# A change to a kernel

A Trainium2 kernel in Tile. Each change is traced through the code before it is run; then its result is given, and at the end why.

## The inputs

From the reference program:

~~~python
kernel_name = 'mk_sandwich_d2_jaxref_r8_d8c273'
~~~

The reference program's inputs, by name, type and shape:

~~~text
L0_attn_x: float32 [4, 1024, 128]
L0_attn_time_decay: float32 [128]
L0_attn_time_first: float32 [128]
L0_attn_time_shift: float32 [1, 1, 128]
L0_attn_Wk: float32 [128, 128]
L0_attn_Wv: float32 [128, 128]
L0_attn_Wr: float32 [128, 128]
L0_attn_Wck: float32 [512, 128]
L0_attn_Wcv: float32 [128, 512]
L0_attn_Wcr: float32 [128, 128]
L0_attn_ln1_w: float32 [128]
L0_attn_ln1_b: float32 [128]
L0_attn_ln2_w: float32 [128]
L0_attn_ln2_b: float32 [128]
L0_ffn_w_gate: float32 [16, 128]
L0_ffn_w1_e: float32 [16, 64, 128]
L0_ffn_w3_e: float32 [16, 64, 128]
L0_ffn_w2_e: float32 [16, 128, 64]
L0_ffn_w1_s: float32 [128, 128]
L0_ffn_w3_s: float32 [128, 128]
L0_ffn_w2_s: float32 [128, 128]
L1_attn_Wq: float32 [128, 128]
L1_attn_Wk: float32 [128, 128]
L1_attn_Wv: float32 [128, 128]
L1_attn_Wbeta: float32 [128, 32]
L1_attn_bbeta: float32 [32]
L1_attn_Wo: float32 [128, 128]
L1_attn_bo: float32 [128]
L1_attn_ln_gamma: float32 [128]
L1_attn_ln_beta: float32 [128]
L1_ffn_attn_norm_w: float32 [128]
L1_ffn_ffn_norm_w: float32 [128]
L1_ffn_wq: float32 [128, 128]
L1_ffn_wk: float32 [32, 128]
L1_ffn_wv: float32 [32, 128]
L1_ffn_wo: float32 [128, 128]
L1_ffn_gate_w: float32 [8, 128]
L1_ffn_expert_w: float32 [8, 128, 128]
~~~

## The kernel

This version passes the check below. Parts that the changes do not touch are left out, as marked.

~~~python
from collections import deque
from contextlib import ExitStack
import numpy as np
import concourse.bass as bass
import concourse.tile as tile
from concourse import mybir
from concourse.masks import make_causal_mask, make_identity
from concourse._compat import with_exitstack
FP = mybir.dt.float32
BF = mybir.dt.bfloat16
AF = mybir.ActivationFunctionType
ALU = mybir.AluOpType
AX = mybir.AxisListType
PSUM = bass.MemoryType.PSUM
P = 128
NB = 4
T = 1024
CH = 512
NH = T // CH
NBLK = T // P
# ... lines 21 to 25 left out
VI = {n: i for i, n in enumerate(VECS)}
def r3(ap, a):
    return ap.rearrange("p (a b) -> p a b", a=a)
@with_exitstack
def sandwich(ctx: ExitStack, tc: tile.TileContext, x, vecs, cmats, rope, wa, wb, wc, wd, out):
# ... lines 31 to 39 stand in the diff
    center, mean, selden = (cm[:, i * P : (i + 1) * P] for i in range(3))
    into = r3(cm[:, 3 * P :], 2)
# ... lines 42 to 46 left out
    xT = [const.tile([P, T], FP, name=f"xT{b}") for b in range(NB)]
    means = const.tile([P, NB, NBLK], FP, name="means")
# ... lines 49 to 57 left out
    wbt = pb.tile([P, 3 * 1024 + 3 * 128 + 16], FP, name="wbt")
# ... lines 59 to 68 left out
    eps5 = filled(1e-5, "eps5")
# ... lines 70 to 72 left out
    class Room:
        def __init__(self, pool, stage, bufs, sbuf=None, own=""):
            self.pool, self.stage, self.bufs, self.sbuf, self.own = pool, stage, bufs, sbuf, own
        def __call__(self, shape, name, dt=FP):
            return self.pool.tile(shape, dt, tag="mm" + self.stage, name=name, bufs=self.bufs)
        def scratch(self, tag, shape=(P, CH), bufs=2):
            return self.sbuf.tile(list(shape), FP, tag=tag + self.own, name=tag, bufs=bufs)
    def chunk(h):
        return slice(h * CH, (h + 1) * CH)
    def rstd(var, eps, scale=1.0, to=None):
        r = var if to is None else to
        nc.scalar.activation(r, var, AF.Ln, bias=eps, scale=scale)
        nc.scalar.activation(r, r, AF.Exp, scale=-0.5)
        return r
    def mean_square(pp, src, bias=0.0):
# ... lines 88 to 93 stand in the diff
        nc.scalar.activation(dst, dst, AF.Ln, bias=one)
        nc.scalar.activation(dst, dst, AF.Exp, scale=-1.0)
    def project(pp, lhsT, rhs, name):
        ps = pp([P, CH], name)
        nc.tensor.matmul(ps, lhsT=lhsT, rhs=rhs, start=True, stop=True)
        return ps
    def topk(vals, nb, n_e, k, restart, pool):
# ... lines 101 to 106 stand in the diff
        nc.vector.tensor_tensor(sel, vals, thr, op=ALU.is_gt)
# ... lines 108 to 113 stand in the diff
        flat = "p n e -> p (n e)"
        nc.vector.tensor_tensor_scan(
# ... lines 116 to 121 stand in the diff
        return sel
    def restarts(nb, n_e, pool, name):
# ... lines 124 to 127 left out
    def normalized(w, nb, n_e, plus, pool):
        s = pool.tile([P, nb, 1], FP, name="wsum")
        nc.vector.tensor_reduce(s, w, AX.X, ALU.add)
# ... lines 131 to 133 left out
        nc.vector.tensor_mul(w, w, s.to_broadcast([P, nb, n_e]))
    nfirst = const.tile([P, 1], FP, name="nfirst")
    nc.gpsimd.tensor_scalar_mul(nfirst, vec("time_first"), -1.0)
    def stage_a(b, pp):
# ... lines 138 to 141 left out
        x1 = buf("x1", (P, T))
        h2 = buf("h2", (P, T + 1))
# ... lines 144 to 152 left out
        def keep(t, which, h):
            if h + 1 < NH:
                nc.gpsimd.tensor_copy(carry[:, which : which + 1], t[:, CH : CH + 1])
        def sigmoid_steps(dst, src, plus=0.0):
            nc.vector.tensor_scalar(dst, src, plus, -41.0, ALU.add, ALU.max)
# ... lines 158 to 162 left out
        for h in range(NH):
# ... lines 164 to 172 left out
            pt = pp([P, CH], "x_t")
# ... lines 174 to 177 left out
            var = mean_square(pp, xT[b][:, c])
            yield
            rs = rstd(var, eps5, to=pp.scratch("rs"))
# ... lines 181 to 241 left out
            var = mean_square(pp, pc_)
            yield
            rs = rstd(var, eps5, to=pp.scratch("rs"))
# ... lines 245 to 250 left out
        for h in range(NH):
# ... lines 252 to 261 left out
            for j in range(4):
                kc = pa.tile([P, CH], FP, tag="kc", name="kc", bufs=4)
                nc.scalar.activation(kc, project(pp, wat[:, 3 + j, :], xx2, "kc_ps"), AF.Relu)
                nc.scalar.activation(kc, kc, AF.Square)
                kcs.append(kc)
# ... lines 267 to 270 left out
            yield from later_r
# ... lines 272 to 274 left out
            pc_ = project(pp, center, rc, "ln_c")
            var = mean_square(pp, pc_)
            yield
            rs = rstd(var, eps5, to=pp.scratch("rs"))
            yield
            nc.vector.tensor_mul(rc, pc_, rs)
            nc.gpsimd.tensor_add(xT[b][:, c], xT[b][:, c], rc)
            yield
    tri = pb.tile([P, 4, 4], FP, name="tri")
# ... lines 284 to 286 left out
    restart16 = restarts(NBLK, 16, pb, "restart16")
    w1 = r3(wbt[:, 0:1024], 8)
    w3 = r3(wbt[:, 1024:2048], 8)
    w2 = r3(wbt[:, 2048:3072], 8)
    w1s, w3s, w2s = (wbt[:, 3072 + i * P : 3072 + (i + 1) * P] for i in range(3))
    wgate = wbt[:, 3456:3472]
    def centered(w3d, n, pool, name):
        m = pool.tile([P, n, 1], FP, name=name, bufs=1)
        nc.vector.tensor_reduce(m, w3d, AX.X, ALU.add)
        nc.vector.tensor_scalar_mul(m, m, 1.0 / P)
        nc.gpsimd.tensor_sub(w3d, w3d, m.to_broadcast([P, n, P]))
    centered(w2, 8, pb, "w2mean")
    centered(w2s.unsqueeze(1), 1, pb, "w2smean")
    ready_b = {}
    def gates_b(b, pp):
# ... lines 302 to 311 stand in the diff
        for n in range(NBLK):
# ... lines 313 to 330 stand in the diff
        nc.vector.tensor_tensor(second, hi[:, :, 0], hi[:, :, 1], op=ALU.min)
        other = pb.tile([P, NBLK * 4], FP, name="other")
# ... lines 333 to 338 stand in the diff
        gt = pb.tile(shape, FP, name="gt")
        nc.vector.tensor_tensor(gt, theirs, mine, op=ALU.is_gt)
        ge = pb.tile(shape, FP, name="ge")
# ... lines 342 to 347 stand in the diff
        masked = pb.tile([P, NBLK, 16], FP, name="masked")
# ... lines 349 to 355 stand in the diff
        for h in range(NH):
# ... lines 357 to 404 stand in the diff
    wrot = const.tile([P, 2, P], FP, name="wrot", bufs=1)
    for i in range(2):
        src = wqk[i].rearrange("p (h a d) -> p h a d", a=2, d=4)
        dst = wrot[:, i, :].rearrange("p (h a d) -> p h a d", a=2, d=4)
        nc.gpsimd.tensor_copy(dst[:, :, 0, :], src[:, :, 1, :])
        nc.gpsimd.tensor_copy(dst[:, :, 1, :], src[:, :, 0, :])
    wbrep = const.tile([P, 2, P], FP, name="wbrep", bufs=1)
    for c in range(2):
        nc.gpsimd.tensor_copy(
            wbrep[:, c, :].rearrange("p (h d) -> p h d", d=8),
            wbeta[:, :, c : c + 1].to_broadcast([P, 16, 8]),
        )
    centered(wo_c.unsqueeze(1), 1, const, "womean")
# ... lines 418 to 420 left out
    with tc.tile_pool(name="pp0", bufs=1, space=PSUM) as pp0:
        for i, name in enumerate(("bo", "ln_beta")):
            ps = pp0.tile([P, 1], FP, name="less_ps", bufs=1)
            nc.tensor.matmul(ps, lhsT=center, rhs=vec(name), start=True, stop=True)
            nc.vector.tensor_copy(less[:, i : i + 1], ps)
    bo_c, beta_c = less[:, 0:1], less[:, 1:2]
    rope3 = rope.rearrange("p (a t) -> p a t", a=2)
    LAG = 8
# ... lines 429 to 442 stand in the diff
                return pc.tile([P, CH], FP, tag=f"st{i}", name=f"st{i}")
            tags = ["qs", "st0", "qs", "st1", "qs", "beta0", "qs", "st0", "qs", "st1", "beta1", "phi0"]
            tag = tags[own["n"] % len(tags)]
            own["n"] += 1
            return pc.tile([P, CH], FP, tag=tag, name=f"st{i}", bufs={"qs": 5, "st0": 2, "st1": 2}.get(tag, 1))
        behind_c = pc.tile([P, 2, 9], FP, tag="behind_c", name="behind_c")
        for h in range(NH):
            c = chunk(h)
            n2 = pc.tile([P, CH], FP, tag="n2", name="n2", bufs=1)
            if banks is None:
                phi = [pc.tile([P, CH], FP, tag=f"phi{i}", name=f"phi{i}", bufs=1) for i in range(2)]
                beta = [pc.tile([P, CH], FP, tag=f"beta{i}", name=f"beta{i}", bufs=1) for i in range(2)]
            else:
                phi = [
                    banks.tile([P, CH], FP, tag="q", name="q_phi"),
# ... lines 458 to 465 stand in the diff
            nc.vector.tensor_mul(n2, xT[b][:, c], rs)
            yield
            pv = project(pp, wv_c, n2, "v_ps")
            yield
            v = pc.tile([P, CH], FP, tag="o", name="v")
            nc.scalar.copy(v, pv)
            yield
            rows = dram.tile([P, CH], FP, tag="v", name="v_rows")
            nc.sync.dma_start(out=rows, in_=v)
            by_e = rows.rearrange("(h e) t -> e h t", e=8)
# ... lines 476 to 487 stand in the diff
                    pbt = beta[i]
                    nc.tensor.matmul(pbt, lhsT=wbrep[:, i, :], rhs=n2, start=True, stop=True)
                yield
                nc.gpsimd.tensor_add(u, u, w)
                nc.vector.tensor_scalar(beta[i], pbt, vec(f"bbeta{i}"), -41.0, ALU.add, ALU.max)
                yield
                nc.vector.tensor_scalar_min(w, u, 0.0)
                nc.scalar.activation(beta[i], beta[i], AF.Exp, scale=-1.0)
                nc.scalar.activation(beta[i], beta[i], AF.Ln, bias=one)
                yield
                nc.scalar.activation(w, w, AF.Exp)
                nc.scalar.activation(beta[i], beta[i], AF.Exp, scale=-1.0)
                yield
                nc.vector.scalar_tensor_tensor(phi[i], u, 0.0, w, op0=ALU.max, op1=ALU.add)
# ... lines 502 to 504 left out
            order = [8, 0, 1, 2, 3, 4, 5, 6, 7]
            values, kvs, sts, sums_e = {}, {8: k}, {}, {}
            def fetch(e):
                values[e] = pc.tile([P, CH], FP, tag="vrep", name="vrep", bufs=3)
                nc.sync.dma_start(out=values[e], in_=by_e[e].unsqueeze(1).to_broadcast([16, 8, CH]))
            def keyed(e):
                kvs[e] = pc.tile([P, CH], FP, tag="kv", name="kv")
                nc.gpsimd.tensor_mul(kvs[e], values.pop(e), k)
            def scan(e, i):
# ... lines 514 to 516 left out
                nc.vector.tensor_tensor_scan(
                    sts[e][i], beta[i], kvs[e], before if h else 0.0, op0=ALU.mult, op1=ALU.add,
                )
            def add(e):
                s0, s1 = sts.pop(e)
                if h + 1 < NH:
                    for i, st in enumerate((s0, s1)):
                        nc.scalar.copy(behind_c[:, i, e : e + 1], st[:, CH - 1 : CH])
                if banks is None:
                    sums_e[e] = [pc.tile([P, CH], FP, tag="qs", name="qs", bufs=5)]
                    nc.gpsimd.tensor_add(sums_e[e][0], s0, s1)
                else:
                    sums_e[e] = [s0, s1]
# ... lines 530 to 535 left out
            for n, e in enumerate(order + [None, None, None]):
# ... lines 537 to 545 left out
                if 1 <= n <= len(order):
                    add(order[n - 1])
                yield
                if 2 <= n <= len(order) + 1:
                    times_q(order[n - 2])
                yield
                if n == 3:
                    den = pp([P, CH], "den_ps")
                    parts = sums_e.pop(8)
                    for m, s_ in enumerate(parts):
                        nc.tensor.matmul(den, lhsT=selden, rhs=s_, start=(m == 0), stop=(m == len(parts) - 1))
                    yield
                    qz = pc.tile([P, CH], FP, tag="qz", name="qz", bufs=1)
                    nc.scalar.activation(qz, den, AF.Ln, bias=eps6)
                    nc.scalar.activation(qz, qz, AF.Exp, scale=-1.0)
                if n in ((7, 11) if banks is None else (6, 10)):
                    part = n // 8
                    pn = pp([P, CH], "num_ps")
                    four = [sums_e.pop(4 * part + e4) for e4 in range(4)]
                    for m in range(len(four[0])):
                        for e4 in range(4):
                            nc.tensor.matmul(
                                pn[32 * e4 : 32 * e4 + 32, :], lhsT=into[:, part, :], rhs=four[e4][m],
# ... lines 569 to 571 left out
                    o = pc.tile([P, CH], FP, tag="o", name="o")
                    nc.vector.tensor_mul(o, pn, qz)
                    os.append(o)
            yield
            po = pp([P, CH], "o_ps")
# ... lines 577 to 583 stand in the diff
            rs = rstd(var, eps5)
            yield
            nc.vector.tensor_mul(hh, hh, rs)
# ... lines 587 to 593 stand in the diff
            rs = rstd(var, eps5)
            yield
            nc.vector.tensor_mul(ho, ho, rs)
            yield
# ... lines 598 to 603 stand in the diff
    pp_c = ctx.enter_context(tc.tile_pool(name="pp1c", bufs=1, space=PSUM))
    banks_b, banks_a, banks_q = ExitStack(), ExitStack(), ExitStack()
    pp_b = banks_b.enter_context(tc.tile_pool(name="pp1b", bufs=1, space=PSUM))
    pp_a = banks_a.enter_context(tc.tile_pool(name="pp1a", bufs=1, space=PSUM))
    SIDE, BEHIND = 3, 12
    rooms_a = [Room(pp_a, "a", 3, pa, f"_{i}") for i in range(SIDE)]
    room_b = Room(pp_b, "b", 3, pb)
    running, waiting = [], list(range(NB))
    count = 0
    while running or waiting:
        if waiting and (len(running) == 0 or (len(running) < SIDE and count >= BEHIND)):
            b = waiting.pop(0)
            running.append(stage_a(b, rooms_a[b % SIDE]))
            count = 0
        running = [g for g in running if not next(g, True)]
        count += 1
    banks_a.close()
# ... lines 621 to 639 stand in the diff
    nc.gpsimd.tensor_copy(identb, ident)
    later = pk.tile([P, 4, P], BF, name="later")
# ... lines 642 to 644 left out
        nc.gpsimd.tensor_copy(later[:, k, :], m)
    wv_d, wo_d, wgate_d = wdt[:, 160:192], wdt[:, 192:320], wdt[:, 320:328]
# ... lines 647 to 659 stand in the diff
    moving = deque()
    now, due = [0], []
    def later_on(ticks, fn):
        due.append((now[0] + ticks, fn))
    def heads(b, h):
        c = chunk(h)
        if h == 0:
            vas[b] = pe.tile([P, NBLK, 4, 32], FP, tag="va", name="va")
# ... lines 668 to 674 stand in the diff
        n3 = n3s[b, h] = pe.tile([P, CH], FP, tag="n3", name="n3", bufs=4)
        a = pe.tile([P, CH], FP, tag="a", name="a", bufs=1)
        var = yield from mean_square_steps(room_f, xT[b][:, c])
        rs = rstd(var, eps5, to=room_f.scratch("rs"))
        both = rstd(var, eps11, scale=1.0 + 1e-6)
        yield
        nc.gpsimd.tensor_mul(n3, xT[b][:, c], rs)
# ... lines 682 to 701 stand in the diff
            nc.tensor.matmul(pv[:, j, :], lhsT=a[:, j * P : (j + 1) * P], rhs=wv_d, start=True, stop=True)
        yield
# ... lines 704 to 728 stand in the diff
        ms = pe.tile([P, 2, 16], FP, tag="ms", name="ms", bufs=3)
        def late(h0):
            sc = to_max([P, CH], "sm")
            view = r3(sc[:, : in_bank * n_s], in_bank)
# ... lines 733 to 739 stand in the diff
                view[:, :, n_s - P :], lhsT=identb, rhs=later[:, :in_bank, :], start=False, stop=True,
                skip_group_check=True,
            )
# ... lines 743 to 749 stand in the diff
            left = pe.tile([P, 16], FP, tag="ml", name="ml", bufs=3)
            top = ms[:, 0]
            if half:
# ... lines 753 to 757 left out
            def turned():
                pm = to_max([48, P], "m_ps", BF)
                nc.tensor.transpose(pm, mp.rearrange("p i h -> p (i h)"), identb)
                def kept():
                    mt = pe.tile([48, P], BF, tag="mt", name="mt", bufs=3)
                    nc.vector.tensor_copy(mt, pm)
                    def placed():
                        for k in range(3):
                            nc.sync.dma_start(
                                out=qr[KROWS + k : KROWS + k + 1, :, tb], in_=mt[16 * k : 16 * k + 16, :]
                            )
                    later_on(3, placed)
                later_on(1, kept)
            later_on(5, turned)
        units = [lambda h0=h0: late(h0) for h0 in range(0, 16, in_bank)]
        if half:
# ... lines 774 to 781 stand in the diff
                if (j, g) == (0, 0):
                    pavs[b, i] = pp([P, CH], "av")
                nc.tensor.matmul(
                    pavs[b, i][32 * g : 32 * g + 32, :], lhsT=va[:, j, g, :], rhs=pr, start=(j == 0), stop=(j == i),
                )
            if j == i:
                later_on(1, finish)
# ... lines 789 to 798 stand in the diff
                nc.gpsimd.affine_select(
                    out=every, in_=every, compare_op=ALU.is_ge, fill=0.0, base=0,
# ... lines 801 to 825 stand in the diff
        yield from wait_for_it()
        nc.scalar.activation(den, den, AF.Ln)
        nc.scalar.activation(den, den, AF.Exp, scale=-1.0)
        yield
        yield
        nc.gpsimd.tensor_mul(num, num, den)
# ... lines 832 to 838 stand in the diff
    def experts(b, h):
        yield from wait_for_it()
        yield from project_out(b, h)
# ... lines 842 to 860 stand in the diff
        yield
        nc.scalar.activation(lg, lg, AF.Exp)
        yield
        yield
        nc.vector.tensor_mul(sel, sel, lg)
        normalized(sel, 4, 8, 0.0, pd)
# ... lines 867 to 877 stand in the diff
        row = dram.tile([8, CH], FP, tag="row", name="row")
        nc.sync.dma_start(out=row, in_=comb)
# ... lines 880 to 912 stand in the diff
        yield
# ... lines 914 to 924 stand in the diff
        nc.sync.dma_start(
            out=out[b, h * CH : (h + 1) * CH, :].rearrange("(n p) c -> p n c", p=P), in_=last,
# ... lines 927 to 929 left out
    blocks = [(b, i) for b in range(NB) for i in range(NBLK)]
    def units_of(n):
        first = weighted(*blocks[n])
# ... lines 933 to 941 stand in the diff
            yield u
            while done < len(second) and (done + 1) * len(first) <= (k + 1) * len(second):
                yield second[done]
# ... lines 945 to 957 stand in the diff
    def advance():
        if next(coming, True):
            owed[0] = -1.0e9
    def tick():
        now[0] += 1
        while due and min(due, key=lambda d: d[0])[0] <= now[0]:
# ... lines 964 to 966 left out
        if moving and next(moving[0], True):
            moving.popleft()
        owed[0] += PER_TICK
        if owed[0] >= 1.0:
            owed[0] -= 1.0
            advance()
        owed[1] = min(owed[1] + PER_TICK_BEHIND, 1.0)
        if behind_it and owed[1] >= 1.0:
            owed[1] -= 1.0
            if next(behind_it[0], True):
# ... lines 977 to 1011 stand in the diff
        while held:
            held[0][0]()
            tick()
        while due or behind_it:
            tick()
def _constants():
# ... lines 1018 to 1026 left out
    freq = np.arange(T, dtype=np.float32)[:, None] * inv.astype(np.float32)[None, :]
    cos, sin = np.cos(freq).T, np.sin(freq).T
    rope = np.zeros((P, 2, T), np.float32)
# ... lines 1030 to 1033 left out
def _arrays(i):
# ... lines 1035 to 1045 left out
    def rows(w):
        return w.reshape(-1, P, w.shape[1]).transpose(1, 0, 2).reshape(P, -1)
    wa = [a[L0 + "Wk"].T, a[L0 + "Wv"].T, a[L0 + "Wr"].T, a[L0 + "Wck"].T, rows(a[L0 + "Wcv"].T), a[L0 + "Wcr"].T]
# ... lines 1049 to 1065 left out
def kernel(**inputs):
# ... lines 1067 to 1070 left out
    for name, a in _arrays(inputs).items():
        a = np.ascontiguousarray(a)
        arrays[f"in_{name}_dram"] = a
        args.append(nc.dram_tensor(f"in_{name}_dram", a.shape, mybir.dt.from_np(a.dtype), kind="ExternalInput").ap())
# ... lines 1075 to 1079 left out
~~~

## The check

Each version is built for the chip and then run in the instruction-level simulator with its race detector on. The run must end, and the outputs must be finite and agree with the reference within bounds. A version can fail by a data race, a semaphore race, a deadlock, NaN or inf, wrong values, a read of memory that it has not written, or a refusal by the build. The simulator fills memory that was never written with NaN and refuses most reads of bytes that still belong to an earlier tile. Tile gives a tile its slot at its first write; tiles of one tag take their slots in the order in which the code first writes them, while other ready work may be reordered; a deadlock over slots is found when the kernel is built.

## Change 1, to the kernel above

~~~diff
--- before.py
+++ after.py
@@ -31,9 +31,9 @@
     nc = tc.nc
     const = ctx.enter_context(tc.tile_pool(name="const", bufs=1))
     dram = ctx.enter_context(tc.tile_pool(name="dram", bufs=2, space=bass.MemoryType.DRAM))
-    for_a, for_b = ExitStack(), ExitStack()
+    for_a = ExitStack()
     pa = for_a.enter_context(tc.tile_pool(name="pa", bufs=1, side="left"))
-    pb = for_b.enter_context(tc.tile_pool(name="pb", bufs=1, side="right"))
+    pb = ctx.enter_context(tc.tile_pool(name="pb", bufs=1, side="right"))
     nc.scalar.preload_act_table_set("natural_log_exp_and_others")
     cm = const.tile([P, 3 * P + 64], FP, name="cm")
     nc.sync.dma_start(out=cm, in_=cmats)
@@ -88,6 +88,13 @@
         sq = pp.scratch("rs")
         nc.scalar.activation(sq, src, AF.Square, bias=bias)
         return project(pp, mean, sq, "ln_v")
+    def mean_square_steps(pp, src):
+        sq = pp.scratch("rs")
+        nc.scalar.activation(sq, src, AF.Square)
+        yield
+        ps = project(pp, mean, sq, "ln_v")
+        yield
+        return ps
     def sigmoid(dst, src, plus=0.0):
         nc.vector.tensor_scalar(dst, src, plus, -41.0, ALU.add, ALU.max)
         nc.scalar.activation(dst, dst, AF.Exp, scale=-1.0)
@@ -101,6 +108,7 @@
         v8 = pool.tile([P, nb, 8], FP, name="v8")
         for n in range(nb):
             nc.vector.max(out=v8[:, n, :], in_=vals[:, n, :])
+        yield
         shape = [P, nb, n_e]
         thr = v8[:, :, k - 1 : k].to_broadcast(shape)
         sel = pool.tile(shape, FP, name="sel")
@@ -108,6 +116,7 @@
         eq = pool.tile(shape, FP, name="eq")
         nc.vector.tensor_tensor(eq, vals, thr, op=ALU.is_equal)
         left = pool.tile([P, nb, 1], FP, name="left")
+        yield
         nc.vector.tensor_reduce(left, sel, AX.X, ALU.add)
         nc.vector.tensor_scalar(left, left, -1.0, float(k), ALU.mult, ALU.add)
         nth = pool.tile(shape, FP, name="nth")
@@ -116,6 +125,7 @@
             nth.rearrange(flat), restart.rearrange(flat), eq.rearrange(flat), 0.0,
             op0=ALU.mult, op1=ALU.add,
         )
+        yield
         nc.vector.tensor_tensor(nth, nth, left.to_broadcast(shape), op=ALU.is_le)
         nc.vector.tensor_mul(eq, eq, nth)
         nc.vector.tensor_add(sel, sel, eq)
@@ -302,10 +312,10 @@
         n1 = []
         ready_b[b] = n1, dram.tile([16, 8, T], FP, tag="rows", name="rows")
         for h in range(NH):
-            var = mean_square(pp, xT[b][:, chunk(h)])
-            yield
+            var = yield from mean_square_steps(pp, xT[b][:, chunk(h)])
             rs = rstd(var, eps5)
-            n1.append(pb.tile([P, CH], FP, tag="n1", name="n1", bufs=3))
+            yield
+            n1.append(pb.tile([P, CH], FP, tag="n1", name="n1", bufs=2))
             nc.vector.tensor_mul(n1[h], xT[b][:, chunk(h)], rs)
             yield
         pg = pp([P, NBLK, 16], "gate_ps")
@@ -313,18 +323,23 @@
             nc.tensor.matmul(
                 pg[:, n, :], lhsT=n1[n // 4][:, n % 4 * P : (n % 4 + 1) * P], rhs=wgate, start=True, stop=True
             )
-        yield
+            if n % 4 == 3:
+                yield
         s = pb.tile([P, NBLK, 16], FP, name="s")
         nc.vector.tensor_scalar_max(s, pg, -87.0)
+        yield
         nc.scalar.activation(s, s, AF.Exp, scale=-1.0)
+        yield
         nc.vector.tensor_scalar_add(s, s, 1.0)
         nc.vector.reciprocal(s, s)
+        yield
         pairs = s.rearrange("p n (a b) -> p (n a) b", b=2)
         hi = pb.tile([P, NBLK * 4, 2], FP, name="hi")
         lo = pb.tile([P, NBLK * 4, 2], FP, name="lo")
         flat = "p a b -> p (a b)"
         nc.vector.tensor_max(hi.rearrange(flat), pairs[:, :, 0], pairs[:, :, 1])
         nc.vector.tensor_tensor(lo.rearrange(flat), pairs[:, :, 0], pairs[:, :, 1], op=ALU.min)
+        yield
         best = pb.tile([P, NBLK * 4], FP, name="best")
         nc.vector.tensor_max(best, hi[:, :, 0], hi[:, :, 1])
         second = pb.tile([P, NBLK * 4], FP, name="second")
@@ -333,6 +348,7 @@
         nc.vector.tensor_max(other, lo[:, :, 0], lo[:, :, 1])
         nc.vector.tensor_max(second, second, other)
         nc.vector.tensor_add(best, best, second)
+        yield
         shape = [P, NBLK, 4, 4]
         mine = r3(best, NBLK).unsqueeze(3).to_broadcast(shape)
         theirs = r3(best, NBLK).unsqueeze(2).to_broadcast(shape)
@@ -342,6 +358,7 @@
         nc.vector.tensor_tensor(ge, theirs, mine, op=ALU.is_equal)
         nc.vector.tensor_mul(ge, ge, tri.unsqueeze(1).to_broadcast(shape))
         nc.vector.tensor_add(gt, gt, ge)
+        yield
         allowed = pb.tile([P, NBLK, 4], FP, name="allowed")
         nc.vector.tensor_reduce(allowed, gt, AX.X, ALU.add)
         nc.vector.tensor_single_scalar(allowed, allowed, 2.0, op=ALU.is_lt)
@@ -349,7 +366,8 @@
         m4 = masked.rearrange("p n (g e) -> p n g e", g=4)
         a4 = allowed.unsqueeze(3).to_broadcast(shape)
         nc.vector.tensor_mul(m4, s.rearrange("p n (g e) -> p n g e", g=4), a4)
-        sel = topk(masked, NBLK, 16, 4, restart16, pb)
+        sel = yield from topk(masked, NBLK, 16, 4, restart16, pb)
+        yield
         nc.vector.tensor_mul(sel, sel, s)
         normalized(sel, NBLK, 16, 1e-6, pb)
         yield
@@ -357,48 +375,60 @@
             pt = pp([16, CH], "comb_ps")
             for j in range(4):
                 nc.tensor.transpose(pt[:, j * P : (j + 1) * P], sel[:, h * 4 + j, :], ident)
-            comb = pb.tile([16, CH], FP, tag="comb", name="comb")
+            yield
+            comb = pb.tile([16, CH], FP, tag="gate", name="comb", bufs=3)
             nc.scalar.copy(comb, pt)
+            yield
             nc.sync.dma_start(
                 out=ready_b[b][1][:, :, chunk(h)], in_=comb.unsqueeze(1).to_broadcast([16, 8, CH])
             )
             yield
-    def stage_b(b, pp):
-        n1, rows = ready_b.pop(b)
-        pairs_of = rows.rearrange("(c e) k t -> c (e k) t", e=2)
-        for h in range(NH):
-            c = chunk(h)
-            py = pp([P, CH], "y_ps")
-            hid = []
-            def add_up(last):
-                w, a = hid.pop(0)
-                nc.tensor.matmul(py, lhsT=w, rhs=a, start=(w is w2s), stop=last)
-            for j in [8, 0, 1, 2, 3, 4, 5, 6, 7]:
-                shared = j == 8
-                pgate = project(pp, w1s if shared else w1[:, j, :], n1[h], "g_ps")
-                pup = project(pp, w3s if shared else w3[:, j, :], n1[h], "u_ps")
-                a = pb.tile([P, CH], FP, tag="hid", name="hid", bufs=4)
-                nc.vector.tensor_scalar_max(a, pgate, -41.0)
-                g = pb.tile([P, CH], FP, tag="g", name="g", bufs=2)
-                nc.scalar.activation(g, a, AF.Exp, scale=-1.0)
+    def gate_of(b, h, j):
+        gate = pb.tile([P, CH], FP, tag="gate", name="gate", bufs=3)
+        rows = ready_b[b][1].rearrange("(c e) k t -> c (e k) t", e=2)
+        nc.sync.dma_start(out=gate, in_=rows[j][:, chunk(h)].unsqueeze(1).to_broadcast([16, 8, CH]))
+        return gate
+    def stage_b(b, h, pp, bank_y):
+        n1, c = ready_b[b][0][h], chunk(h)
+        order = [8, 0, 1, 2, 3, 4, 5, 6, 7]
+        py = bank_y([P, CH], "y")
+        pgs, pups, acts, sigs = {}, {}, {}, {}
+        gates = {j: gate_of(b, h, j) for j in range(3)}
+        for n in range(len(order) + 3):
+            if n < len(order):
+                j = order[n]
+                pgs[n] = project(pp, w1s if j == 8 else w1[:, j, :], n1, "g_ps")
+            if n - 1 in acts:
+                g = sigs[n - 1] = pb.tile([P, CH], FP, tag="g", name="g", bufs=2)
+                nc.scalar.activation(g, acts[n - 1], AF.Exp, scale=-1.0)
                 nc.scalar.activation(g, g, AF.Ln, bias=one)
                 nc.scalar.activation(g, g, AF.Exp, scale=-1.0)
-                nc.vector.tensor_mul(a, pup, a)
-                if not shared:
-                    gate = pb.tile([P, CH], FP, tag="gate", name="gate", bufs=3)
-                    nc.sync.dma_start(out=gate, in_=pairs_of[j][:, c].unsqueeze(1).to_broadcast([16, 8, CH]))
-                    nc.gpsimd.tensor_mul(a, a, gate)
-                nc.vector.tensor_mul(a, a, g)
-                hid.append((w2s if shared else w2[:, j, :], a))
-                if len(hid) > 2:
-                    add_up(False)
-                yield
-            add_up(False)
-            add_up(True)
-            rs = rstd(mean_square(pp, py), eps5, to=pp.scratch("rs"))
-            nc.vector.tensor_mul(rs, py, rs)
-            nc.gpsimd.tensor_add(xT[b][:, c], xT[b][:, c], rs)
-            yield
+                nc.vector.tensor_mul(acts[n - 1], pups.pop(n - 1), acts[n - 1])
+            if n - 2 in sigs:
+                nc.vector.tensor_mul(acts[n - 2], acts[n - 2], sigs.pop(n - 2))
+            yield
+            if n < len(order):
+                acts[n] = pb.tile([P, CH], FP, tag="hid", name="hid", bufs=4)
+                nc.vector.tensor_scalar_max(acts[n], pgs.pop(n), -41.0)
+                pups[n] = project(pp, w3s if j == 8 else w3[:, j, :], n1, "u_ps")
+            if n >= 2 and n - 1 < len(order):
+                nc.gpsimd.tensor_mul(acts[n - 1], acts[n - 1], gates.pop(order[n - 1]))
+                if order[n - 1] + 3 < 8:
+                    gates[order[n - 1] + 3] = gate_of(b, h, order[n - 1] + 3)
+            if n >= 3:
+                j_ = order[n - 3]
+                nc.tensor.matmul(
+                    py, lhsT=w2s if j_ == 8 else w2[:, j_, :], rhs=acts.pop(n - 3),
+                    start=(n == 3), stop=(n - 3 == len(order) - 1),
+                )
+            yield
+        var = yield from mean_square_steps(pp, py)
+        rs = rstd(var, eps5, to=pp.scratch("rs"))
+        yield
+        nc.vector.tensor_mul(rs, py, rs)
+        yield
+        nc.gpsimd.tensor_add(xT[b][:, c], xT[b][:, c], rs)
+        yield
     wqk = [wct[:, i * P : (i + 1) * P] for i in range(2)]
     wv_c, wo_c = wct[:, 2 * P : 3 * P], wct[:, 3 * P : 4 * P]
     wbeta = wct[:, 4 * P :].rearrange("p (h c) -> p h c", c=2)
@@ -429,14 +459,7 @@
     def wait_for_it():
         for _ in range(LAG):
             yield
-    def mean_square_steps(pp, src):
-        sq = pp.scratch("rs")
-        nc.scalar.activation(sq, src, AF.Square)
-        yield
-        ps = project(pp, mean, sq, "ln_v")
-        yield
-        return ps
-    def stage_c(b, pp, banks=None):
+    def stage_c(b, pp, banks=None, then=None):
         own = {"n": 0}
         def state(i):
             if banks is None:
@@ -458,8 +481,9 @@
                     pc.tile([P, CH], FP, tag="phi1", name="phi1", bufs=1),
                 ]
                 beta = [banks.tile([P, CH], FP, tag=f"beta{i}", name=f"beta{i}_ps") for i in range(2)]
-            turn = pc.tile([P, 2, CH], FP, tag="turn", name="turn", bufs=1)
-            nc.sync.dma_start(out=turn, in_=rope3[:, :, c])
+            turn = [pc.tile([P, CH], FP, tag="vrep", name=f"turn{i}", bufs=3) for i in range(2)]
+            for i in range(2):
+                nc.sync.dma_start(out=turn[i], in_=rope3[:, i, c])
             var = yield from mean_square_steps(pp, xT[b][:, c])
             rs = rstd(var, eps5)
             yield
@@ -476,12 +500,12 @@
             for i in range(2):
                 straight = project(pp, wqk[i], n2, "qk_ps")
                 yield
-                u = pc.tile([P, CH], FP, tag="u", name="u", bufs=1)
-                w = pc.tile([P, CH], FP, tag="w", name="w", bufs=1)
-                nc.vector.tensor_mul(u, straight, turn[:, 0, :])
+                u = pc.tile([P, CH], FP, tag="kv", name="u")
+                w = pc.tile([P, CH], FP, tag="kv", name="w")
+                nc.vector.tensor_mul(u, straight, turn[0])
                 turned = project(pp, wrot[:, i, :], n2, "rot_ps")
                 yield
-                nc.vector.tensor_mul(w, turned, turn[:, 1, :])
+                nc.vector.tensor_mul(w, turned, turn[1])
                 if banks is None:
                     pbt = project(pp, wbrep[:, i, :], n2, "beta_ps")
                 else:
@@ -577,7 +601,7 @@
             for i in range(2):
                 nc.tensor.matmul(po, lhsT=wo_c, rhs=os[i], start=(i == 0), stop=(i == 1))
             yield
-            hh = pc.tile([P, CH], FP, tag="u", name="hh", bufs=1)
+            hh = pc.tile([P, CH], FP, tag="kv", name="hh")
             nc.vector.scalar_tensor_tensor(hh, po, bo_c, n2, op0=ALU.add, op1=ALU.add)
             yield
             var = yield from mean_square_steps(pp, hh)
@@ -587,7 +611,7 @@
             yield
             pg = project(pp, gcenter, hh, "g_ps")
             yield
-            ho = pc.tile([P, CH], FP, tag="w", name="ho", bufs=1)
+            ho = pc.tile([P, CH], FP, tag="kv", name="ho")
             nc.scalar.activation(ho, pg, AF.Identity, bias=beta_c)
             yield
             var = yield from mean_square_steps(pp, ho)
@@ -598,6 +622,8 @@
             yield
             nc.gpsimd.tensor_add(xT[b][:, c], xT[b][:, c], ho)
             yield
+            if then is not None:
+                yield from then(b, h)
     def whole(steps):
         for _ in steps:
             pass
@@ -621,19 +647,14 @@
     for_a.close()
     pc = ctx.enter_context(tc.tile_pool(name="pc", bufs=2, side="left", reuse_waits="tile"))
     room_c = Room(pp_c, "c", 2, pc)
-    def experts_b(b):
-        ahead = gates_b(b + 1, room_b) if b + 1 < NB else iter(())
-        for n, _ in enumerate(stage_b(b, room_b)):
-            if n in (3, 5) or 10 < n < 18:
-                next(ahead, None)
-        whole(ahead)
     pp_q = banks_q.enter_context(tc.tile_pool(name="pp1q", bufs=1, space=PSUM, reuse_waits="tile"))
     whole(gates_b(0, room_b))
-    experts_b(0)
+    for h in range(NH):
+        whole(stage_b(0, h, room_b, room_b))
     whole(stage_c(0, room_c, pp_q))
     pk = ctx.enter_context(tc.tile_pool(name="pk", bufs=1, side="left", reuse_waits="tile"))
     pe = ctx.enter_context(tc.tile_pool(name="pe", bufs=2, side="left", reuse_waits="tile"))
-    room_f = room_c
+    room_f, room_m = room_c, Room(pp_c, "c", 2, pb)
     wdt = pk.tile([P, 128 + 32 + 32 + 128 + 8], FP, name="wdt")
     nc.sync.dma_start(out=wdt, in_=wd[:, 0:328])
     identb = pk.tile([P, P], BF, name="identb")
@@ -647,13 +668,16 @@
     restart8 = restarts(4, 8, pk, "restart8")
     QSCALE = float(1.0 / np.sqrt(8).astype(np.float32))
     KROWS, ROWS = 72, 75
-    keys_r = [pk.tile([P, NH, 4, CH], BF, name=f"keys_r{i}") for i in range(2)]
+    keys_r = [pk.tile([P, 4, CH], BF, name=f"keys_r{i}") for i in range(3)]
     for kr in keys_r:
         nc.gpsimd.memset(kr[64:128], -1.0)
     def parts3(dst, src):
         nc.gpsimd.tensor_sub(src, src, dst[:, 0])
         nc.gpsimd.tensor_copy(dst[:, 1], src)
         nc.gpsimd.tensor_sub(dst[:, 2], src, dst[:, 1])
+    def keys_of(b, h):
+        return keys_r[(b * NH + h) % 3]
+    QT = 2 * P
     n3s, qrs, vas, drams, sums, pavs = {}, {}, {}, {}, {}, {}
     held = deque()
     behind_it = deque()
@@ -668,7 +692,7 @@
             nc.gpsimd.memset(vas[b], 0.0)
             nc.gpsimd.memset(vas[b][:, :, :, 8:9], 1.0)
             drams[b] = (
-                dram.tile([NH, 3, P, CH], BF, tag="dq", name="dq"),
+                dram.tile([T // QT, 3, P, QT], BF, tag="dq", name="dq"),
                 dram.tile([NH, 3, 32, CH], BF, tag="dk", name="dk"),
             )
         dq, dk = drams[b]
@@ -682,20 +706,22 @@
         nc.vector.scalar_tensor_tensor(a, xT[b][:, c], vec("attn_norm_w"), both, op0=ALU.mult, op1=ALU.mult)
         yield
         for w, n, scale, to, name in (
-            (wdt[:, 128:160], 32, 1.0, dk, "k"), (wdt[:, 0:128], P, QSCALE, dq, "q"),
+            (wdt[:, 128:160], 32, 1.0, [dk[h]], "k"), (wdt[:, 0:128], P, QSCALE, [dq[2 * h], dq[2 * h + 1]], "q"),
         ):
             ps = room_f([n, CH], name + "_ps")
             nc.tensor.matmul(ps, lhsT=w, rhs=a, start=True, stop=True)
             yield
             whole_ = pe.tile([n, CH], FP, tag="whole", name=name + "w", bufs=1)
-            part = pe.tile([n, 3, CH], BF, tag="part", name=name + "p", bufs=2)
+            part = pe.tile([n, 3, CH], BF, tag="part", name=name + "p", bufs=1)
             nc.scalar.activation(part[:, 0], ps, AF.Copy, scale=scale)
             nc.scalar.activation(whole_, ps, AF.Copy, scale=scale)
             yield
             parts3(part, whole_)
             yield
             yield
-            nc.sync.dma_start(out=to[h].rearrange("i p t -> p i t"), in_=part)
+            for n_, to_ in enumerate(to):
+                of_ = slice(n_ * CH // len(to), (n_ + 1) * CH // len(to))
+                nc.sync.dma_start(out=to_.rearrange("i p t -> p i t"), in_=part[:, :, of_])
             yield
         pv = room_f([P, 4, 32], "v_ps")
         for j in range(4):
@@ -704,25 +730,28 @@
         for j in range(4):
             nc.vector.tensor_copy(vas[b][:, h * 4 + j, :, 0:8], r3(pv[:, j, :], 4))
         yield
-    def spread(b, h):
-        dq, dk = drams[b]
-        kr = keys_r[b % 2]
-        qr = qrs[b, h] = pe.tile([P, 16, CH], BF, tag="qr", name="qr")
+    def spread_keys(b, h):
         for i in range(3):
             for j in range(3):
-                rows = slice(3 * i + j, KROWS, 9)
                 nc.sync.dma_start(
-                    out=kr[rows, h].rearrange("r g t -> r (g t)"),
-                    in_=dk[h, j].rearrange("(d g) t -> d (g t)", d=8),
+                    out=keys_of(b, h)[3 * i + j : KROWS : 9].rearrange("r g t -> r (g t)"),
+                    in_=drams[b][1][h, j].rearrange("(d g) t -> d (g t)", d=8),
                 )
+            yield
+    def spread_queries(b, n):
+        qr = qrs[b, n] = pe.tile([P, 16, QT], BF, tag="qr", name="qr", bufs=3)
+        for i in range(3):
+            for j in range(3):
                 nc.sync.dma_start(
-                    out=qr[rows].rearrange("r h t -> r (h t)"),
-                    in_=dq[h, i].rearrange("(d h) t -> d (h t)", d=8),
+                    out=qr[3 * i + j : KROWS : 9].rearrange("r h t -> r (h t)"),
+                    in_=drams[b][0][n, i].rearrange("(d h) t -> d (h t)", d=8),
                 )
-                yield
+                if j < 2:
+                    yield
+            yield
     def maxima(b, i):
-        qr, kr = qrs[b, i // 4], keys_r[b % 2]
-        tb = slice(i % 4 * P, (i % 4 + 1) * P)
+        qr = qrs[b, i // 2]
+        tb = slice(i % 2 * P, (i % 2 + 1) * P)
         half = i // 4
         n_s = (i % 4 + 1) * P
         in_bank = CH // n_s
@@ -733,7 +762,7 @@
             for k in range(in_bank):
                 h = h0 + k
                 nc.tensor.matmul(
-                    view[:, k, :], lhsT=qr[0:KROWS, h, tb], rhs=kr[0:KROWS, half, h // 4, 0:n_s],
+                    view[:, k, :], lhsT=qr[0:KROWS, h, tb], rhs=keys_of(b, half)[0:KROWS, h // 4, 0:n_s],
                     start=(k == 0), stop=False, skip_group_check=True,
                 )
             nc.tensor.matmul(
@@ -743,7 +772,9 @@
             nc.vector.tensor_reduce(ms[:, 0, h0 : h0 + in_bank], view, AX.X, ALU.max)
         def early(h):
             sc = to_max([P, CH], "sm")
-            nc.tensor.matmul(sc, lhsT=qr[0:KROWS, h, tb], rhs=kr[0:KROWS, 0, h // 4, :], start=True, stop=True)
+            nc.tensor.matmul(
+                sc, lhsT=qr[0:KROWS, h, tb], rhs=keys_of(b, 0)[0:KROWS, h // 4, :], start=True, stop=True
+            )
             nc.vector.tensor_reduce(ms[:, 1, h : h + 1], sc, AX.X, ALU.max)
         def rows():
             mp = pe.tile([P, 3, 16], BF, tag="mp", name="mp", bufs=3)
@@ -774,8 +805,9 @@
             units += [lambda h=h: early(h) for h in range(16)]
         return units + [rows]
     def weighted(b, i):
-        qr, kr, va = qrs[b, i // 4], keys_r[b % 2], vas[b]
-        tb = slice(i % 4 * P, (i % 4 + 1) * P)
+        qr, va = qrs[b, i // 2], vas[b]
+        tb = slice(i % 2 * P, (i % 2 + 1) * P)
+        ta = slice(i % 4 * P, (i % 4 + 1) * P)
         def products():
             for _ in range(4):
                 j, g, pr = held.popleft()[1:]
@@ -789,10 +821,10 @@
         def unit(j, g):
             sc = scores([P, CH], "sc")
             nc.tensor.matmul(
-                sc, lhsT=kr[0:ROWS, j // 4, g, j % 4 * P : (j % 4 + 1) * P], rhs=qr[0:ROWS, 4 * g : 4 * g + 4, tb],
+                sc, lhsT=keys_of(b, j // 4)[0:ROWS, g, j % 4 * P : (j % 4 + 1) * P], rhs=qr[0:ROWS, 4 * g : 4 * g + 4, tb],
                 start=True, stop=True,
             )
-            pr = pd.tile([P, CH], FP, tag="pr", name="pr", bufs=10)
+            pr = pd.tile([P, CH], FP, tag="pr", name="pr", bufs=9)
             nc.scalar.activation(pr, sc, AF.Exp)
             if j == i:
                 every = r3(pr, 4)
@@ -801,25 +833,25 @@
                     pattern=[[0, 4], [1, P]], channel_multiplier=-1,
                 )
             held.append((products, j, g, pr))
-            if len(held) > 7:
+            if len(held) > 6:
                 held[0][0]()
         def finish():
-            av = pd.tile([P, CH], FP, tag="avs", name="av_sb")
+            av = pd.tile([P, CH], FP, tag="avs", name="av_sb", bufs=1)
             nc.scalar.copy(av, pavs.pop((b, i)))
             if i % 4 == 0:
-                sums[b, i // 4] = dram.tile([4, 4, 9, CH], FP, tag="sums", name="sums")
+                sums[b, i // 4] = dram.tile([4, 4, 9, CH], FP, tag="sums", name="sums", bufs=4)
             to = sums[b, i // 4].rearrange("g r d t -> g d r t")
             def stored():
                 for g in range(4):
-                    nc.sync.dma_start(out=to[g][:, :, tb], in_=r3(av[32 * g : 32 * g + 9, :], 4))
+                    nc.sync.dma_start(out=to[g][:, :, ta], in_=r3(av[32 * g : 32 * g + 9, :], 4))
                 if i % 4 == 3:
                     behind_it.append(experts(b, i // 4))
             later_on(4, stored)
         return [lambda j=j, g=g: unit(j, g) for j in range(i + 1) for g in range(4)]
     def project_out(b, h):
         n3, of = n3s[b, h], sums.pop((b, h))
-        num = pd.tile([P, CH], FP, tag="share", name="num", bufs=3)
-        den = pd.tile([P, CH], FP, tag="every", name="den", bufs=4)
+        num = pb.tile([P, CH], FP, tag="hid", name="num", bufs=4)
+        den = pb.tile([P, CH], FP, tag="gate", name="den", bufs=3)
         heads_of = of.rearrange("g r d t -> (g r) d t")
         nc.sync.dma_start(out=den, in_=heads_of[:, 8:9].to_broadcast([16, 8, CH]))
         nc.sync.dma_start(out=num, in_=heads_of[:, 0:8])
@@ -832,7 +864,7 @@
         yield
         yield
         yield
-        po = room_f([P, CH], "wo_ps")
+        po = room_m([P, CH], "wo_ps")
         nc.tensor.matmul(po, lhsT=wo_d, rhs=num, start=True, stop=True)
         nc.vector.tensor_add(n3, po, n3)
         yield
@@ -842,19 +874,19 @@
         c = chunk(h)
         hT = n3s[b, h]
         n4 = pd.tile([P, CH], FP, tag="n4", name="n4", bufs=1)
-        var = yield from mean_square_steps(room_f, hT)
+        var = yield from mean_square_steps(room_m, hT)
         rs = rstd(var, eps6)
         yield
         nc.vector.scalar_tensor_tensor(n4, hT, vec("ffn_norm_w"), rs, op0=ALU.mult, op1=ALU.mult)
         yield
-        pg = room_f([P, 4, 8], "gate_ps")
+        pg = room_m([P, 4, 8], "gate_ps")
         for n in range(4):
             nc.tensor.matmul(pg[:, n, :], lhsT=n4[:, n * P : (n + 1) * P], rhs=wgate_d, start=True, stop=True)
         yield
         lg = pd.tile([P, 4, 8], FP, name="lg")
         nc.vector.tensor_copy(lg, pg)
         yield
-        sel = topk(lg, 4, 8, 2, restart8, pd)
+        sel = yield from topk(lg, 4, 8, 2, restart8, pd)
         top = pd.tile([P, 4, 1], FP, name="top")
         nc.vector.tensor_reduce(top, lg, AX.X, ALU.max)
         nc.vector.tensor_sub(lg, lg, top.to_broadcast([P, 4, 8]))
@@ -867,11 +899,11 @@
         yield
         yield
         yield
-        pt = room_f([8, CH], "comb_ps")
+        pt = room_m([8, CH], "comb_ps")
         for n in range(4):
             nc.tensor.transpose(pt[:, n * P : (n + 1) * P], sel[:, n, :], ident)
         yield
-        comb = pd.tile([8, CH], FP, tag="last", name="comb", bufs=1)
+        comb = pb.tile([8, CH], FP, tag="gate", name="comb", bufs=3)
         nc.scalar.copy(comb, pt)
         yield
         yield
@@ -880,33 +912,33 @@
         yield
         gates = []
         def spread_gate():
-            every = pd.tile([P, CH], FP, tag="every", name="every", bufs=4)
+            every = pb.tile([P, CH], FP, tag="gate", name="every", bufs=3)
             nc.sync.dma_start(out=every, in_=row[len(gates)].partition_broadcast(P))
             gates.append(every)
-        for e in range(4):
+        for e in range(3):
             spread_gate()
         yield from wait_for_it()
-        y = room_f([P, CH], "y")
+        y = room_y([P, CH], "y")
         nc.tensor.matmul(y, lhsT=center, rhs=hT, start=True, stop=False)
         shares = []
         def weigh():
-            shares.append(pd.tile([P, CH], FP, tag="share", name="share", bufs=3))
+            shares.append(pb.tile([P, CH], FP, tag="hid", name="share", bufs=4))
             nc.gpsimd.tensor_mul(shares[-1], n4, gates[len(shares) - 1])
-        weigh()
-        yield
-        weigh()
-        yield
+        for _ in range(2):
+            weigh()
+            spread_gate()
+            yield
         for e in range(8):
-            if 1 <= e < 5:
-                spread_gate()
             if e < 6:
                 weigh()
+            if len(gates) < 8:
+                spread_gate()
             yield
             nc.tensor.matmul(y, lhsT=wexp[:, e, :], rhs=shares[e], start=False, stop=(e == 7))
             yield
         nc.scalar.copy(n4, y)
         yield
-        var = yield from mean_square_steps(room_f, n4)
+        var = yield from mean_square_steps(room_m, n4)
         rs = rstd(var, eps5)
         yield
         nc.vector.tensor_mul(n4, n4, rs)
@@ -914,11 +946,11 @@
         nc.gpsimd.tensor_add(n4, n4, xT[b][:, c])
         yield
         yield
-        px = room_f([P, 4, P], "x_t")
+        px = room_m([P, 4, P], "x_t")
         for j in range(4):
             nc.tensor.transpose(px[:, j, :], n4[:, j * P : (j + 1) * P], ident)
         yield
-        last = pd.tile([P, 4, P], FP, tag="last", name="last", bufs=1)
+        last = pb.tile([P, 4, P], FP, tag="g", name="last", bufs=2)
         nc.vector.tensor_add(last, px, means[:, b, h * 4 : h * 4 + 4].unsqueeze(2).to_broadcast([P, 4, P]))
         for _ in range(4):
             yield
@@ -933,9 +965,9 @@
         second = []
         if n + AHEAD < len(blocks):
             b, i = blocks[n + AHEAD]
-            assert (b, i // 4) in qrs
             while moving:
                 whole(moving.popleft())
+            assert (b, i // 2) in qrs
             second = maxima(b, i)
         done = 0
         for k, u in enumerate(first):
@@ -945,13 +977,18 @@
                 done += 1
         yield from second[done:]
     ready = set()
+    def headed(b, h):
+        yield from heads(b, h)
+        ready.add((b, h))
     def front():
         for b in range(1, NB):
-            if b >= 2:
-                yield from stage_c(b, room_f)
-            for h in range(NH):
-                yield from heads(b, h)
-                ready.add((b, h))
+            yield from stage_c(b, room_f, then=headed)
+    def experts16(b):
+        if b not in ready_b:
+            yield from gates_b(b, room_m)
+        for h in range(NH):
+            if (b, h) not in ready_16:
+                yield from stage_b(b, h, room_m, room_y)
     coming = front()
     PER_TICK, PER_TICK_BEHIND = 0.5, 0.85
     owed = [0.0, 0.0]
@@ -977,35 +1014,47 @@
                 behind_it.popleft()
     for h in range(NH):
         whole(heads(0, h))
-        whole(spread(0, h))
-    for b in range(1, NB):
-        experts_b(b)
-    whole(stage_c(1, room_c, pp_q))
+        whole(spread_keys(0, h))
+        for n in range(2 - h):
+            whole(spread_queries(0, n + 2 * h))
+    ready_16 = {(1, 0)}
+    whole(gates_b(1, room_b))
+    whole(stage_b(1, 0, room_b, room_b))
     banks_q.close()
     banks_b.close()
-    for_b.close()
     pd = ctx.enter_context(tc.tile_pool(name="pd", bufs=2, side="right", reuse_waits="tile"))
-    pm, ps, pav = (
-        ctx.enter_context(tc.tile_pool(name="pp2" + n, bufs=1, space=PSUM, reuse_waits="tile")) for n in "msd"
+    pm, ps, pav, py_ = (
+        ctx.enter_context(tc.tile_pool(name="pp2" + n, bufs=1, space=PSUM, reuse_waits="tile")) for n in "msdy"
     )
-    to_max, scores, pp = Room(pm, "m", 3), Room(ps, "s", 2), Room(pav, "d", 1)
+    to_max, scores, pp, room_y = Room(pm, "m", 2), Room(ps, "s", 2), Room(pav, "d", 1), Room(py_, "y", 1)
     wexp = pd.tile([P, 8, P], FP, name="wexp", bufs=1)
     nc.sync.dma_start(out=wexp, in_=wd[:, 328:].rearrange("p (e o) -> p e o", e=8))
     centered(wexp, 8, pd, "wmean")
     with tc.manual_schedule():
+        for b in (1, 2):
+            behind_it.append(experts16(b))
         for n in range(AHEAD):
             for u in maxima(*blocks[n]):
                 u()
                 tick()
         for n, (b, i) in enumerate(blocks):
-            if i == 0 and b:
-                while (b, 1) not in ready:
+            if i == 0:
+                while (b, 1) not in ready and b:
                     advance()
-                later_on(8, lambda b=b: moving.append(spread(b, 1)))
+                if b:
+                    later_on(6, lambda b=b: moving.append(spread_keys(b, 1)))
+                    later_on(6, lambda b=b: moving.append(spread_queries(b, 2)))
+            if i == 2:
+                later_on(4, lambda b=b: moving.append(spread_queries(b, 3)))
             if i == 5 and b + 1 < NB:
                 while (b + 1, 0) not in ready:
                     advance()
-                moving.append(spread(b + 1, 0))
+                moving.append(spread_keys(b + 1, 0))
+                moving.append(spread_queries(b + 1, 0))
+            if i == 6 and b + 3 < NB:
+                behind_it.append(experts16(b + 3))
+            if i == 6 and b + 1 < NB:
+                later_on(4, lambda b=b: moving.append(spread_queries(b + 1, 1)))
             for u in units_of(n):
                 u()
                 tick()
~~~

### Trace

**1. The diff, in order.**
- `pb` moves from `for_b` to `ctx`, so it stays on the right side to the end; `pd` now sits beside it.
- `mean_square_steps` moves up; `topk` becomes a generator.
- `gates_b` gains yields; tag `n1` goes 3 to 2; `comb` takes tag `gate`.
- `stage_b` handles one half `h` as a software pipeline, with its accumulator from `bank_y`.
- `stage_c` gains `then`; `turn` takes tag `vrep`, and `u`, `w`, `hh`, `ho` take `kv`.
- `keys_r` becomes three half-length tiles; `qr` holds 256 queries with 3 bufs; `dq` is split in quarters; `spread` is split in two.
- `project_out` and `experts` move to `pb` tags and `room_m`, `room_y`; `pr` 9, `avs` 1, `sums` 4, `part` 1.
- The driver runs `experts16` from `behind_it` and all of `stage_c(1..3)` from `front`; PSUM becomes m 2, s 2, d 1, y 1.

**2. Names and generators.** Both printed callers of `topk` use `yield from`. `mean_square_steps` is defined before `gates_b` is first driven. `ready_16` is bound before `experts16` first runs, and `room_y` before the `with`. `experts16(1)` finds 1 in `ready_b` and skips (1,0).

**3. PSUM banks.** Before the final phase: c 2, b 3, and the q pool. `banks_q` then `banks_b` close, the reverse of opening. Then c 2 + m 2 + s 2 + d 1 + y 1 = 8 banks. With `to_max` at 2, is a third live tile possible? `pm` lives from `turned` to `kept`, one tick, and each `sm` is read in its own unit, so two suffice.

**4. `stage_b` loop.** n=0: `pgs[0]`, `acts[0]`, `pups[0]`. n=1: sigmoid and product of 0; `acts[1]`. n=2: `acts[0]` times its sigmoid, `acts[1]` times gate 0, gate 3 fetched. n=3: matmul of 0 with `start`. n=9: `acts[8]` meets `pups[8]` and gate 7. n=10: its sigmoid. n=11: matmul of 8 with `stop`. Gates 0–7 are each popped once, after three prefetches. `hid`: at n the tiles n, n-1, n-2, n-3 live, four of four. `g`: two of two. The factors are those of the old code.

**5. Slots in `room_b`.** `py` is first written at n=3. From then `py`, `pups[n-1]` and `pgs[n]` are three of three; the old loop also held `py` through 18 projections. It fits.

**6. Slots of `mmc` in the mixed phase.** Can front hold one tile across a yield while `stage_b` needs two? Yes: `pgs[n]` is written before `pups.pop(n - 1)` is read. With `straight` held by front that makes three wants on two banks. Does it lock? The matmul of `pgs[n]` waits; the reader of `pups[n-1]` is a VectorE product that needs only `acts[n-1]` and the first of three ScalarE activations, none of which needs `pgs[n]`. Each engine has its own stream, so the product goes ahead and releases the bank. PE stalls for a while, with no cycle.

**7. Order of `xT` updates.** Must `stage_b(1,1)` be emitted before `stage_c(1)` half 1? It has about 29 steps at 0.85 a tick, some 35 ticks. The forced `advance` first comes at (0,5), after roughly 60 weighted units and as many maxima or more, and only runs to (1,0). Unforced, front makes 0.5 step a tick and half 0 plus heads takes over 60 steps. Half 1 therefore starts later. `experts16(2)` is near 85 steps, emitted by about tick 140; `stage_c(2)` starts near block (1,0), about tick 300. `experts16(3)`, appended at (0,6), follows `experts(0,0)` and ends near tick 350, far ahead of `stage_c(3)` near 590.

**8. Keys.** (b,h) uses tile (2b+h)%3: 0,1,2,0,1,2,0,1. (1,1) rewrites tile 0 after block (1,0) begins; the last reads of (0,0) are in (0,7), already emitted. (2,0) rewrites tile 1 at (1,5), last read in (0,7). (2,1) rewrites tile 2 in (2,0), last read in (1,7). The -1 rows start at 64 and the key DMAs cover rows below 72, leaving 72–74 at -1.

**9. Queries.** The prologue writes quarters 0, 1, 2. (0,3) is written four ticks into block 2, over quarter 0, whose blocks 0 and 1 are emitted. (1,0) comes at block 5 over quarter 1; (1,1) in block 6 over quarter 2, blocks 4–5; (1,2) in (1,0). The old assertion preceded the draining of `moving`, with `spread` appended at i == 5, so passing code implies `AHEAD` ≤ 2. Maxima (0,6) are asked for at block 4, (1,0) at 6, (1,2) at (1,0), (1,4) at (1,2): each after its append, and `moving` is drained before the assertion.

**10. Shapes.** `dq[n, i]` is [128,256] viewed as 8 rows of 16×256, matching `qr[3i+j:72:9]`. `dk[h, j]` gives 8 rows of 4×512, matching a key tile. `part[:, :, of_]` is [128,3,256]. `ta` keeps the half-wide column for `sums`.

**11. Shared `pb` tags.** Only `behind_it[0]` runs, so `experts16` and `experts` do not interleave. In `experts`, each `spread_gate` beyond three follows a `weigh` that frees a slot; shares peak at three of four. `n1` with two suffices since `gates_b(b+1)` follows both halves of b.

**12. `stage_c` tags.** `turn` is last read at i=1, before any printed fetch can run. `u`, `w` are two of two and end with `phi[i]`; `hh`, `ho` come after the scans. Lines 502 to 504, which define `k`, are left out.

**13. `pr`, `avs`, `n3`.** `held` peaks at seven of nine. Finishes are at least four ticks apart and each store was queued earlier. `heads(2,0)` needs `experts(0,0)` gone: about tick 250 against 450.

**14. Space.** `pb` beside `pd` costs tens of KiB; tags were merged and `pr`, `part`, `avs` trimmed. Many tiles are in left-out lines, so the sum cannot be formed.

**15. Forecast.** No printed line gives a fault. The riskiest new access is the read of `xT[1]` by front while `experts16(1)` updates it; pacing plus `while (b + 1, 0) not in ready` keeps it after the update. Residual risks are SBUF space and the shared c banks. The version is expected to pass.

Verdict before the run: it passes the check (chance of passing: 75 in 100).

### Result

The version deadlocked.

~~~text
DeadlockException: Deadlock detected!
Tile n3_7778 (needed by I-7789, InstTensorTensor from kernel.py::705) is waiting for a slot of tag 'n3' (without tag= or offset=, a tile's tag is its name) of pool 'pe' (bufs=4); all of that tag's slots are held by n3_2185, n3_3978, n3_5227, n3_6596.
Tile qp_7804 (needed by I-7805, InstActivation from kernel.py::716) is waiting for a slot of tag 'part' of pool 'pe' (bufs=1); all of that tag's slots are held by kp_7794.
If the tiles on a line above must be live at the same time, raise bufs= for their tag or give some of them another tag.
  line 1125, in kernel: with tile.TileContext(nc) as tc:
~~~

## Trying a fix

Step 13 clears `n3` only for `heads(2,0)`. The tag has four buffers, and the number gaps suggest that n3_7778 is (2,1) and n3_2185 is (0,1), whose last reader stands in `experts(0,1)`. The steps count 0.85 per tick, but `min(owed[1] + PER_TICK_BEHIND, 1.0)` goes 0, 0.85, 1.0, 0: one step in two ticks. The appended `experts16` generators bring roughly 111 steps before `experts(0,0)` and 83 before `experts(0,1)`. At one half per tick, that last one ends near tick 730, while front is forced to (2,1) near 620. The Pool instruction I-7789 then waits for a release emitted behind it. The `part` line likely follows: kp_7794 has readers on Pool behind I-7789. A repair must deliver the pace that step 7 assumed. Lifting the cap does so for every later `n3` too; moving one append would not.

~~~diff
--- before.py
+++ after.py
@@ -1008,5 +1008,5 @@
             owed[0] -= 1.0
             advance()
-        owed[1] = min(owed[1] + PER_TICK_BEHIND, 1.0)
+        owed[1] = min(owed[1] + PER_TICK_BEHIND, 2.0)
         if behind_it and owed[1] >= 1.0:
             owed[1] -= 1.0
~~~

A step is taken whenever the credit reaches 1.0, so the sum before it stays below 2.0 and 0.85 per tick is kept. `experts(0,1)` then ends near tick 440, before `heads(2,1)` near 620; `experts(1,0)` and `experts(1,1)` end near 550 and 730, before `heads(3,0)` and `heads(3,1)`. The step counts include guesses at left-out yields. The new interleaving could expose the two shared `mmc` banks or a later slot wait. Chance of passing: 77 in 100.

The patched version deadlocked.

~~~text
DeadlockException: Deadlock detected!
Tile qs_5240 (needed by I-5241, InstTensorTensor from kernel.py::551) is waiting for a slot of tag 'qs' (without tag= or offset=, a tile's tag is its name) of pool 'pc' (bufs=5); all of that tag's slots are held by qs_4756, qs_4846, qs_4964, qs_5044, qs_5130.
Tile gate_5259 (needed by I-5260, InstDMACopy from kernel.py::389) is waiting for a slot of tag 'gate' (without tag= or offset=, a tile's tag is its name) of pool 'pb' (bufs=3); all of that tag's slots are held by gate_5163, gate_5195, gate_5233.
Tile num_ps_5296 (needed by I-5297, InstMatmult from kernel.py::591) is waiting for a slot of tag 'mmc' of pool 'pp1c' (bufs=2); all of that tag's slots are held by g_ps_5271, u_ps_5286.
If the tiles on a line above must be live at the same time, raise bufs= for their tag or give some of them another tag.
[cut]
~~~

### A second try, on top of the first

The run no longer names `n3`, but it stops at lower numbers, before the old place, so it does not prove that cure. It shows a cycle which the old pace had missed. In `stage_c` without banks, `add(5)` at n = 7 writes a sixth `qs` while 0 to 4 hold the five buffers. Buffer 0 is read only by the `num_ps` matmul, two yields later. Between them `tick` emits `stage_b` steps. Then Pool waits in I-5241 for that matmul, and the `gate` products queue behind it. VectorE waits for such a product before it can free g_ps_5271 and u_ps_5286, and those hold the two `mmc` banks that num_ps_5296 needs. The message is cut there. The repair emits the matmul before `add(5)`: after `times_q(3)` at n = 6 all four inputs exist. More buffers would cost space.

~~~diff
--- before.py
+++ after.py
@@ -583,5 +583,5 @@
                     nc.scalar.activation(qz, den, AF.Ln, bias=eps6)
                     nc.scalar.activation(qz, qz, AF.Exp, scale=-1.0)
-                if n in ((7, 11) if banks is None else (6, 10)):
+                if n in ((6, 11) if banks is None else (6, 10)):
                     part = n // 8
                     pn = pp([P, CH], "num_ps")
~~~

At n = 6 the five `qs` buffers hold 0 to 4, and the numerator matmuls release four before `add(5)`. Pool then waits only on readers already emitted, so the gate products and the banks move on. `n // 8` still gives parts 0 and 1, and `qz` exists since n = 3. The second part peaks at four. Later `n3` slots rest on the estimated pace, and the cut message or left-out lines may hide another slot cycle. Chance of passing: 72 in 100.

The patched version passed the check.

The pass confirms the two hunks together: no wait on `n3`, `qs` or `mmc` deadlocks any more. It was not run on a chip, and the new `(6, 11)` was never run with the old cap. The patch cures the faults for the check. It gives up one round between `times_q(3)` and the first numerator. "Buffer 0 is read only by" the matmul is too strong: `times_q(0)` likely reads it too, in lines left out. "The sum before it stays below 2.0" holds only while `behind_it` has work: when it is empty the credit rises to the new cap of 2.0, and the next work starts with that credit. "A repair must deliver the pace" is too strict as well: the rule asks only for the order of emission, and for the reported pair a queue with `experts(0,1)` ahead of `experts16(3)` could give it.

## Why change 1 failed

For the first fault, the rule is that under `manual_schedule` code order appears to bind, so a slot's last reader must not need anything that queues behind the instruction which waits for that slot. Here the last reader of the old `n3` in `experts(0,1)`, the matmul of `y` with `rhs=hT`, was emitted behind the waiting Pool instruction, and ahead of it in PE's queue stand matmuls whose `pr` needs Pool's `affine_select`, also emitted behind that instruction. The passing kernel had the same cap on `owed[1]`, but emitted all sixteen-expert work before the mixed phase, so `experts(0,1)` was not queued behind it.

The second fault has the same rule within one round of `stage_c`. A wait for a reader emitted later is harmless only while nothing which that reader needs queues behind the wait. Without `banks`, the sixth `qs` was asked for before the matmul that frees the first. That was already so in the passing kernel, where the steps that `behind_it` put between the two came from `experts`, and no `stage_b` step with its Pool product and its VectorE reads of PSUM fell there.

On a chip. The build stops while the instructions are being ordered, so no program exists and nothing reaches a chip.

The trace in hindsight. Step 13 failed: "`heads(2,0)` needs `experts(0,0)` gone: about tick 250 against 450." That pair does hold at the true rate, though about 111 steps at 0.5 a tick come before `experts(0,0)`, so it ends well after tick 250. The pair of (2,1) and (0,1) was never counted, although `experts16(3)` sits between the two `experts` calls in the queue.

Step 7 took "0.85 a tick" from the constant without running the capped credit for two trips. At 0.5, `experts16(2)` ends near tick 220 to 230, not 140, and `experts16(3)` near 565, not 350. Its margin before `stage_c(3)`, near 590 by the trace's own count, is thin rather than "far ahead".

Step 6 asked the right question about the `mmc` banks, but looked only at what the product itself needs. VectorE also takes earlier instructions in order, among them the product with a sigmoid that waits for Pool, and Pool can be stopped by `stage_c`. Step 12 went through the tags of `stage_c` and left out `qs`, where `bufs=5` and n = 7 are printed.

Step 15 named `xT[1]` as the riskiest access; the slots were riskier. It also leaned on `while (b + 1, 0) not in ready`, but that loop only pushes the front on and cannot hold a read back.

Step 5 has a smaller slip: in the old loop `py` is first written by the `add_up(False)` of the third round, so it held its slot through the 12 projections after that, not 18.

To carry over. When work is added to a credit-paced queue, run the credit update for a few ticks to get the true rate. Then compare, for every reuse of a slot and not just the first, when the old tile's last reader is emitted against the new tile's first write, forced advances included. Where that reader comes later, even by two yields, follow what the stopped engine holds up in the work emitted between them.
